# A change to a kernel

A Trainium2 kernel in raw Bass. Each change is traced through the code before it is run; then its result is given, and at the end why.

## The inputs

From the reference program:

~~~python
kernel_name = 'mk_xattn_ffn_d2_seqx_r2_33b522'
~~~

The reference program's inputs, by name, type and shape:

~~~text
x: float32 [2, 1024, 512]
ctx_1024: float32 [2, 2048, 512]
mask_BxS2_if0: int32 [2, 2048]
L0_xattn_Wq: float32 [512, 512]
L0_xattn_bq: float32 [512]
L0_xattn_Wk: float32 [512, 512]
L0_xattn_bk: float32 [512]
L0_xattn_Wv: float32 [512, 512]
L0_xattn_bv: float32 [512]
L0_xattn_Wo: float32 [512, 512]
L0_xattn_bo: float32 [512]
L0_ffn_W_qkv: float32 [512, 1536]
L0_ffn_b_qkv: float32 [1536]
L0_ffn_W_gate: float32 [512, 8]
L0_ffn_b_gate: float32 [8]
L0_ffn_W_experts: float32 [8, 512, 512]
L0_ffn_b_experts: float32 [8, 512]
L1_xattn_Wk: float32 [512, 512]
L1_xattn_bk: float32 [512]
L1_xattn_Wv: float32 [512, 512]
L1_xattn_bv: float32 [512]
L1_xattn_Wq: float32 [512, 512]
L1_xattn_bq: float32 [512]
L1_xattn_Woff: float32 [80, 512]
L1_xattn_boff: float32 [80]
L1_xattn_Wo: float32 [512, 512]
L1_xattn_bo: float32 [512]
L1_ffn_W_enc: float32 [512, 1024]
L1_ffn_b_enc: float32 [1024]
L1_ffn_W_s2c: float32 [1024, 64]
L1_ffn_b_s2c: float32 [64]
L1_ffn_Wr: float32 [64, 8]
L1_ffn_br: float32 [8]
L1_ffn_W1: float32 [8, 64, 512]
L1_ffn_b1: float32 [8, 512]
L1_ffn_W2: float32 [8, 512, 64]
L1_ffn_b2: float32 [8, 64]
L1_ffn_W_c2s: float32 [64, 1024]
L1_ffn_b_c2s: float32 [1024]
L1_ffn_W_dec: float32 [1024, 512]
L1_ffn_b_dec: float32 [512]
L1_ffn_ln_g: float32 [512]
L1_ffn_ln_b: float32 [512]
~~~

## The kernel

This version passes the check below. Parts that the changes do not touch are left out, as marked.

~~~python
from contextlib import ExitStack
import concourse.bass as bass
from concourse import mybir
F32 = mybir.dt.float32
F32R = mybir.dt.float32r
BF16 = mybir.dt.bfloat16
I32 = mybir.dt.int32
ALU = mybir.AluOpType
ACT = mybir.ActivationFunctionType
X = mybir.AxisListType.X
P = 128
B, S, T, D = 2, 1024, 2048, 512
H, HD = 16, 32
C = D // P
G = 512
TT = G // P
NK5 = 5
NS = H * NK5
# ... lines 19 to 21 left out
HID, MM, EH, E1 = 1024, 64, 512, 8
V1 = HD + 1
EPS = 1e-5
SCALE = float(HD) ** -0.5
class Steps:
    def __init__(self, eng, sem, per):
        self.eng, self.sem, self.per = eng, sem, per
    def begin(self, it):
        self.it, self.k = it, 0
    def did(self, ins):
        ins.then_inc(self.sem, 1)
        self.k += 1
        return ins
    def settle(self):
        self.eng.wait_ge(self.sem, self.it * self.per + self.k)
    def end(self):
        assert self.k == self.per, f"{self.k} steps, not {self.per}"
class Tools:
    def __init__(self, nc, ctx, tag):
        self.nc, self.ctx, self.tag, self.own = nc, ctx, tag, []
    def sb(self, name, shape, dt=F32):
        return self.ctx.enter_context(self.nc.sbuf_tensor(f"{self.tag}_{name}", shape, dt))
    def ps(self, name, shape, dt=F32):
        return self.ctx.enter_context(self.nc.psum_tensor(f"{self.tag}_{name}", shape, dt))
    def sem(self, name):
        self.own.append(self.nc.alloc_semaphore(f"{self.tag}_{name}"))
        return self.own[-1]
# ... lines 49 to 53 left out
    def retire(self):
        self.nc.clear_and_free_semaphores(self.own)
        self.nc.all_engine_barrier()
def row_of(vec, n):
    return bass.AP(vec.tensor, vec.offset, [[0, P], [1, n]])
def layer_norm(steps, eng, passed, x, out, stats, mv, rstd, TT=TT):
# ... lines 60 to 75 left out
    for _ in range(3):
# ... lines 77 to 80 left out
        steps.did(eng.scalar_tensor_tensor(out=y, in0=sq, scalar=1.5, in1=y, op0=ALU.add, op1=ALU.mult))
# ... lines 82 to 90 left out
        made = t.sem("made")
        passed = t.sems("passed", 4)
        block = t.block()
        @block.gpsimd
        def _(pool):
            pool.memset(ident[:, :], 0.0).then_inc(made, 1)
            pool.memset(identb[:, :], 0.0).then_inc(made, 1)
            pool.memset(ahead[:, :, :], 0.0).then_inc(made, 1)
            pool.wait_ge(made, 3)
            for m in (ident, identb):
                pool.affine_select(out=m[:, :], in_=m[:, :], compare_op=ALU.not_equal, fill=1.0, base=0,
                                   pattern=[[-1, P]], channel_multiplier=1).then_inc(made, 1)
            pool.affine_select(out=ahead[:, :, :], in_=ahead[:, :, :], compare_op=ALU.is_ge, fill=1.0, base=0,
                               pattern=[[-1, E0], [1, E0]], channel_multiplier=0).then_inc(made, 1)
            pool.wait_ge(made, 6)
# ... lines 106 to 120 left out
        mm = pe.matmul(out, ll, rh, start=False, stop=(c == n - 1))
    return mm
def project_context(nc, ctxT, wkT0, bk0, wvT0, bv0, wkT1, bk1, wvT1, bv1, k_hi, k_lo, v_ones, tables):
    NG = B * T // G
    W = (wkT0, wvT0, wkT1, wvT1)
    with ExitStack() as ctx:
# ... lines 127 to 130 left out
        rows = t.sb("rows", [P, 3, D])
        x = t.sb("x", [P, 2, C, G])
        xh, xl = t.sb("xh", [P, 2, C, G], F32R), t.sb("xl", [P, 2, C, G], F32R)
        kh, kl = t.sb("kh", [P, 2, C, G], F32R), t.sb("kl", [P, 2, C, G], F32R)
# ... lines 135 to 137 left out
        R = 8
# ... lines 139 to 141 left out
        full, free = t.sems("full", R), t.sems("free", R)
        hi_done, out_ready, kv_ready = t.sem("hi_done"), t.sem("out_ready"), t.sem("kv_ready")
        out_free, kv_free = t.sems("out_free", 2), t.sem("kv_free")
        stored, kv_stored, preset, zeroed, zeros_out = (t.sem(n) for n in ("stored", "kv_stored", "preset", "zeroed", "zeros_out"))
        N = 4 * TT
        passed = t.sems("passed", 4)
        block = t.block()
        @block.sync
        def _(sp):
            for i, src in enumerate(W):
                if i >= 2:
                    sp.wait_ge(x_lo[i % 2], i // 2)
                sp.dma_start(x[:, i % 2, :, :], src.rearrange("(c p) n -> p c n", p=P)).then_inc(x_in[i % 2], 16)
            sp.dma_start(bk0_c[:, :], bk0.rearrange("(c p) -> p c", p=P), allow_slow_non_contiguous=True).then_inc(b_in, 16)
            for i, src in enumerate((bv0, bk1, bv1)):
                sp.dma_start(rows[:, i, :], row_of(src, D)).then_inc(b_in, 16)
            xs = ctxT.rearrange("(c p) t -> p c t", p=P)
            with sp.Fori(0, NG // 2) as j:
                for u in range(2):
                    sp.wait_ge(x_lo[u], j + 2)
                    sp.sem_inc(passed[0], 1)
                    sp.dma_start(x[:, u, :, :], xs[:, :, bass.ds((2 * j + u) * G, G)]).then_inc(x_in[u], 16)
# ... lines 164 to 202 left out
        def _(act):
            split_weights(act, None)
            split_group(act, None, 0, 0)
            act.wait_ge(b_in, 16 * 4)
            def group(j, u):
                act.wait_ge(out_free[u], j + 1)
                for o in range(C):
                    act.wait_ge(full[o % R], (2 * j + u) * (N // R) + (o // R + 1))
                    act.activation(kh[:, u, o, :], bank[o % R][:, :], ACT.Identity,
                                   bias=bk0_c[:, o:o + 1]).then_inc(hi_done, 1)
                ahead(act, None, j, u)
            groups(act, group)
# ... lines 215 to 284 left out
def project_query(nc, x_dram, wqT, bq, ident, q_hi, q_lo):
    NG = B * S // G
# ... lines 287 to 291 left out
        ln = t.sb("ln", [P, 2, TT, D])
        lnh, lnl = t.sb("lnh", [P, C, G], F32R), t.sb("lnl", [P, C, G], F32R)
        stats, mv, rstd = t.sb("stats", [P, TT, 6]), t.sb("mv", [P, TT, 2]), t.sb("rstd", [P, 4, TT])
        qh, ql = t.sb("qh", [P, 2, C, G], F32R), t.sb("ql", [P, 2, C, G], F32R)
# ... lines 296 to 298 left out
        w_hi, w_lo = t.sem("w_hi"), t.sem("w_lo")
        dsem, ln_done, t_full, lnh_done, lnl_done = (t.sem(n) for n in ("dve_steps", "ln_done", "t_full", "lnh_done", "lnl_done"))
        q_full, hi_done, lo_done = t.sem("q_full"), t.sem("hi_done"), t.sem("lo_done")
        stored, out_free = t.sem("stored"), t.sem("out_free")
        passed = t.sem("passed")
        block = t.block()
        @block.sync
        def _(sp):
            xs = x_dram.rearrange("(n p) d -> p n d", p=P)
            sp.dma_start(x[0][:, :, :], xs[:, 0:TT, :]).then_inc(x_in[0], 16)
            sp.dma_start(w[:, :, :], wqT.rearrange("(c p) n -> p c n", p=P)).then_inc(w_in, 16)
            sp.dma_start(bq_c[:, :], bq.rearrange("(c p) -> p c", p=P), allow_slow_non_contiguous=True).then_inc(b_in, 16)
            for g in range(1, NG):
                sp.dma_start(x[g][:, :, :], xs[:, g * TT:(g + 1) * TT, :]).then_inc(x_in[g], 16)
# ... lines 313 to 340 left out
        def _(pe):
            pe.sem_inc(lo_done, 1)
            pe.wait_ge(w_lo, 1)
            with pe.Fori(0, NG // 2) as j:
                for u in range(2):
                    g = 2 * j + u
                    pe.wait_ge(ln_done, g + 1)
                    for c in range(C):
                        for n in range(TT):
                            mm = pe.transpose(tb[c][:, n * P:(n + 1) * P], ln[:, u, n, c * P:(c + 1) * P], ident[:, :])
                        mm.then_inc(t_full, 1)
                    pe.wait_ge(lnl_done, g * C + C)
                    pe.wait_ge(lo_done, g * C + 1)
                    for o in range(C):
                        r = slice(o * P, (o + 1) * P)
                        product(pe, qb[o][:, :], lambda c: (wh[:, c, r], wl[:, c, r]), lambda c: (lnh[:, c, :], lnl[:, c, :]),
                                C).then_inc(q_full, 1)
        @block.scalar
        def _(act):
            split(act, None, w[:, :, :], wh[:, :, :], wl[:, :, :], (w_in, 16), None, (w_hi, 1), w_lo)
            act.wait_ge(b_in, 16)
            for g in range(NG):
                for c in range(C):
                    act.wait_ge(t_full, g * C + c + 1)
                    act.copy(lnh[:, c, :], tb[c][:, :]).then_inc(lnh_done, 1)
                act.wait_ge(out_free, g + 1)
                for o in range(C):
                    act.wait_ge(q_full, g * C + o + 1)
                    act.activation(qh[:, g % 2, o, :], qb[o][:, :], ACT.Identity, bias=bq_c[:, o:o + 1]).then_inc(hi_done, 1)
        @block.gpsimd
        def _(pool):
            for _ in range(2):
                pool.sem_inc(out_free, 1)
            hi = q_hi.rearrange("(g c p) t -> g p c t", c=C, p=P)
            lo = q_lo.rearrange("(g c p) t -> g p c t", c=C, p=P)
            with pool.Fori(0, NG // 2) as j:
                for u in range(2):
                    g = 2 * j + u
                    pool.wait_ge(lo_done, g * C + (C + 1))
                    pool.sem_inc(passed, 1)
                    for dst, src in ((hi, qh), (lo, ql)):
                        pool.dma_start(dst[bass.ds(g, 1), :, :, :].rearrange("a p c t -> (a p) c t").bitcast(F32),
                                       src[:, u, :, :].bitcast(F32)).then_inc(stored, 16)
                    pool.wait_ge(stored, 32 * g + 32)
                    pool.sem_inc(out_free, 1)
class Samples:
    HS = H // 2
    SS = NS // 2
    def __init__(self, t, table, qp_dram, idx_dram, wt_dram, out, first, tiles, sums_on_pool=False, into=None):
        HS, SS = self.HS, self.SS
        self.sums_on_pool, self.into = sums_on_pool, into
        self.pool_steps, self.sums_done, self.a_done = t.sem("pool_steps"), t.sem("sums_done"), t.sem("a_done")
        self.table, self.drams, self.first, self.tiles = table, (qp_dram, idx_dram, wt_dram, out), first, tiles
        self.rows = [t.sb(f"rows{i}", [P, SS, 2 * PAIR]) for i in range(2)]
        self.idx = [t.sb(f"idx{i}", [P, SS], I32) for i in range(2)]
        self.wt = [t.sb(f"wt{i}", [P, SS, 2]) for i in range(2)]
        self.qp = [t.sb(f"qp{i}", [P, HS * HD]) for i in range(2)]
# ... lines 398 to 401 left out
        self.idx_in, self.qw_in, self.gathered = t.sems("idx_in", 2), t.sems("qw_in", 2), t.sems("gathered", 2)
        self.steps_sem, self.s_done, self.e_done = t.sem("sample_steps"), t.sem("s_done"), t.sem("e_done")
        self.o_done, self.o_free, self.stored = t.sems("so_done", 2), t.sems("so_free", 2), t.sems("so_stored", 2)
        self.passed = t.sem("samples_passed")
    def gather(self, pool):
        SS, W = self.SS, self.HS * HD
# ... lines 408 to 447 left out
        store(self.tiles - 1, 1)
# ... lines 449 to 454 stand in the diff
        self.load_qw(act, 0, 0)
    def load_idx(self, eng, j, u):
        SS = self.SS
        eng.dma_start(self.idx[u][:, :], self.drams[1][bass.ds((j + self.first) * P, P), u * SS:(u + 1) * SS]).then_inc(self.idx_in[u], 16)
    def load_qw(self, eng, j, u):
        qp_dram, _, wt_dram, _ = self.drams
        SS, W = self.SS, self.HS * HD
# ... lines 462 to 469 left out
        kv, _ = self.views(u)
# ... lines 471 to 490 left out
        kv, _ = self.views(u)
# ... lines 492 to 509 left out
        self.steps = Steps(dve, self.steps_sem, 8 if self.sums_on_pool else 16)
# ... lines 511 to 528 left out
    def weights(self, act, j, u):
        act.wait_ge(self.s_done, 2 * j + (u + 1))
        act.activation(self.s5[:, :, :], self.s5[:, :, :], ACT.Exp, scale=SCALE).then_inc(self.e_done, 1)
        if not (isinstance(j, int) and j == self.tiles - 1 and u == 1):
            self.load_qw(act, *((j, 1) if u == 0 else (j + 1, 0)))
        if not (isinstance(j, int) and j == self.tiles - 1):
            self.load_idx(act, j + 1, u)
    def output(self, dve, j, u):
# ... lines 537 to 546 left out
        else:
            if not self.into:
                dve.wait_ge(self.o_free[u], j + 1)
            o = self.into(j, u) if self.into else self.o[u][:, :]
            for h in (0, HS // 2):
                r = slice(h, h + HS // 2)
                go(dve.tensor_tensor(self.prod[:, :, :, :], kv[:, r, :, 1, :], a10[:, r, :, :].rearrange("p h k m -> p h (k m)")
                                     .unsqueeze(3).to_broadcast([P, HS // 2, 2 * NK5, HD]), ALU.mult))
                go(dve.tensor_reduce(o[:, h * HD:(h + HS // 2) * HD].rearrange("p (h d) -> p h d", h=HS // 2),
# ... lines 556 to 575 stand in the diff
    assert units[NK - 2] == [(2, 0)] and units[NK - 1] == [(2, 1), (2, 2)]
# ... lines 577 to 588 stand in the diff
        ps_b = [t.ps(f"ps_b{i}", [P, S]) for i in range(2)]
        ps_o = [t.ps(f"ps_o{i}", [P, HALF]) for i in range(2)]
        preset, loaded = t.sem("preset"), t.sems("loaded", HU)
        a_full, a_free, negm_done = t.sems("a_full", 2), t.sems("a_free", 2), t.sem("negm_done")
        b_full, exp_done, p_used = t.sems("b_full", 2), t.sems("exp_done", 2), t.sems("p_used", PR)
        o_full, oT_done, turned = t.sems("o_full", 2), t.sems("oT_done", 2), t.sems("turned", 2)
        o_done, o_free, o_out, inv_done = t.sems("o_done", 2), t.sems("o_free", 2), t.sems("o_out", 2), t.sem("inv_done")
        stored = t.sems("stored", 2)
# ... lines 597 to 603 stand in the diff
            qh = q_hi.rearrange("(b g r) t -> b r g t", b=B, g=QG)
            ql = q_lo.rearrange("(b g r) t -> b r g t", b=B, g=QG)
            kh = k_hi.rearrange("(b g r) t -> b r g t", b=B, g=KG)
            kl = k_lo.rearrange("(b g r) t -> b r g t", b=B, g=KG)
# ... lines 608 to 623 stand in the diff
                sp.sem_inc(o_out[i], 1)
            for i in range(2):
                sp.sem_inc(o_out[i], 1)
            for u in range(HU):
                load(batches[0], u, u)
            for nb, b in enumerate(batches):
                base = nb * (H // HU)
# ... lines 631 to 635 left out
                for u in range(HU):
                    k = store(b, H - HU + u, u, base + H // HU - 1)
# ... lines 638 to 643 stand in the diff
                return 0 if behind else None
            if smp:
                assert smp.tiles in (NH // HU - 1, NH // HU)
                return j if not behind or smp.tiles == NH // HU else None
        def turns(j, u, left, step, end):
            for s in range(R, NK):
                step(j, u, s, left)
            if left != 0:
                nj, nu = (j, u + 1) if u + 1 < HU else (j + 1, 0)
                for s in range(R):
                    step(nj, nu, s, None if left is None else left - 1)
            else:
                step(j, u, NK, 0)
            end(j, u)
# ... lines 658 to 663 stand in the diff
            for u in range(HU):
                turns(NH // HU - 1, u, HU - 1 - u, step, end)
        @block.tensor
        def _(pe):
            def unit(j, u, a):
# ... lines 669 to 678 left out
                else:
# ... lines 680 to 682 left out
                    for i in range(2):
                        if not isinstance(at, int) or at > 0:
                            pe.wait_ge(a_free[i], at)
# ... lines 686 to 688 left out
            def with_v(j, u, s):
                pe.wait_ge(exp_done[s % 2], (j * HU + u) * (NK // 2) + (s // 2 + 1))
                if s == 0:
# ... lines 692 to 698 stand in the diff
                n = j * HU + u
                if s == 0:
                    for i in range(2):
                        pe.wait_ge(a_free[i], n * (NA + 1) + (NA + 1))
                if s < NK:
# ... lines 704 to 711 stand in the diff
                            unit(j, u + ahead, a)
                if s > 0:
# ... lines 714 to 737 left out
        def _(act):
            def max_row(j, u):
                if u >= HU:
# ... lines 741 to 753 stand in the diff
                act.activation(p[s % PR][:, :], ps_b[s % 2][:, :], ACT.Exp, scale=SCALE).then_inc(exp_done[s % 2], 1)
                if (1, NA) in units[s] and (left is None or left >= 1):
# ... lines 756 to 769 left out
        def _(dve):
            def unit(j, u, a):
# ... lines 772 to 774 left out
                if a < NA:
                    for i in range(2):
                        dve.wait_ge(a_full[i], n * (NA + 1) + (a + 1))
                        dve.tensor_reduce(mx[:, a, i:i + 1], ps_a[i][:, :], X, ALU.max).then_inc(a_free[i], 1)
                else:
                    for i in range(2):
                        dve.wait_ge(a_free[i], n * (NA + 1) + NA)
# ... lines 782 to 791 stand in the diff
                            unit(j, u + ahead, a)
            def end(j, u):
# ... lines 794 to 799 stand in the diff
                dst = o[i][:, :, :].rearrange("p (a n) d -> p n a d", a=2)
                dve.tensor_tensor(dst, acc[:, :, :, 0:HD], inv[i][:, :, :, :].to_broadcast([P, NQ // 2, 2, HD]),
                                  ALU.mult).then_inc(o_done[i], 1)
                dve.wait_ge(o_done[i], j * 2 + (u // 2 + 1))
                dve.sem_inc(o_free[i], 1)
            for u in range(HU):
                dve.memset(kst[u][96:97, :].bitcast(F32), 1.0).then_inc(preset, 1)
            for i in range(2):
                dve.sem_inc(o_free[i], 1)
# ... lines 809 to 811 left out
            for a in range(EARLY):
                unit(0, 1, a)
# ... lines 814 to 820 stand in the diff
    own = prob.unsqueeze(3).to_broadcast([P, TT, E0, E0])
    steps.did(dve.tensor_tensor(gt, other, own, ALU.is_gt))
    steps.did(dve.tensor_tensor(eq, other, own, ALU.is_equal))
# ... lines 824 to 832 left out
def ffn_moe(nc, x_dram, attn, woT, bo, wqkv, bqkv, wg, bg, we, be, ident, ahead,
            q_hi, q_lo, k_hi, k_lo, v_ones, x_part, batch, samples=None):
    NG = S // G
    G0 = batch * NG
    KS = 4 + E0
    with ExitStack() as ctx:
# ... lines 839 to 845 left out
        rows = t.sb("rows", [P, 2, D])
# ... lines 847 to 850 left out
        acc = t.sb("acc", [P, TT, D])
        ln = ao
# ... lines 853 to 866 left out
        dsem, hi_done = t.sem("dve_steps"), t.sem("hi_done")
# ... lines 868 to 876 left out
        smp = Samples(t, *samples) if samples else None
        row = lambda k: k if k < 4 else k + 1
        block = t.block()
# ... lines 880 to 1031 left out
        def _(dve):
# ... lines 1033 to 1037 left out
            for g in range(NG):
                K0 = g * KS
                def sample(k):
                    if smp and k in SAMPLE_AT:
                        smp.scores(dve, *divmod(HALVES * g + SAMPLE_AT.index(k), 2))
                    if smp and k - 1 in SAMPLE_AT:
                        smp.output(dve, *divmod(HALVES * g + SAMPLE_AT.index(k - 1), 2))
# ... lines 1045 to 1123 left out
                steps.end()
        @block.gpsimd
# ... lines 1126 to 1138 stand in the diff
        mkf = t.sb("mkf", [P, T])
        length, neg_length, inv_length = (t.sb(n, [P, 1]) for n in ("length", "neg_length", "inv_length"))
        pos_i, head_i = t.sb("pos_i", [P, NG, F], I32), t.sb("head_i", [P, A], I32)
        pos, head = t.sb("pos", [P, A]), t.sb("head", [P, A])
        xas, xbs = ([t.sb(f"{n}{g}", [P, TT, D]) for g in range(NG)] for n in ("xa", "xb"))
        lns, xT, qps = [t.sb(f"ln{g}", [P, TT, D]) for g in range(NG)], t.sb("xT", [P, C, G]), [t.sb(f"qp{g}", [P, TT, D]) for g in range(NG)]
# ... lines 1145 to 1147 left out
        wt = t.sb("wt", [P, A, 2])
        idx = t.sb("idx", [P, A], I32)
        tb = [t.ps(f"tb{i}", [P, G]) for i in range(4)]
        m = [t.ps(f"m{i}", [P, G]) for i in range(4)]
        w_in, x_in, made = t.sem("w_in"), t.sems("x_in", NG), t.sem("made")
        mask_in, dsem, bsem = t.sem("mask_in"), t.sem("dve_steps"), t.sem("batch_steps")
        t_full, t_out = t.sems("t_full", 4), t.sems("t_out", 4)
        m_full, m_free = t.sems("m_full", 4), t.sems("m_free", 4)
        ln_done, qp_done, x2_done, idx_done, xT_free, stored = (
            t.sem(n) for n in ("ln_done", "qp_done", "x2_done", "idx_done", "xT_free", "stored"))
        TU = [3, 2, 2, 2]
        passed = t.sems("passed", 4)
        block = t.block()
        @block.sync
        def _(sp):
            xs = x_part.rearrange("(n p) d -> p n d", p=P)
            as_ = attn.rearrange("(n p) d -> p n d", p=P)
            def load(g):
                n = (G0 + g) * TT
                sp.dma_start(xas[g][:, :, :], xs[:, n:n + TT, :]).then_inc(x_in[g], 16)
                sp.dma_start(xbs[g][:, :, :], as_[:, n:n + TT, :]).then_inc(x_in[g], 16)
            sp.dma_start(mk[:, :], mask[batch:batch + 1, :].partition_broadcast(P).rearrange("p a t -> p (a t)")).then_inc(mask_in, 16)
            load(0)
            sp.dma_start(w_q[:, :, :], wqT.rearrange("(c p) n -> p c n", p=P)).then_inc(w_in, 16)
            sp.dma_start(w_off[:, :, :], woffT.rearrange("(c p) n -> p c n", p=P)).then_inc(w_in, 16)
            sp.dma_start(bq_r[:, :], row_of(bq, D)).then_inc(w_in, 16)
# ... lines 1174 to 1200 stand in the diff
                pe.sem_inc(m_free[k], 1)
                pe.sem_inc(t_out[k], 1)
            pe.wait_ge(ln_done, 1)
            pe.wait_ge(w_in, 64)
            for g in range(NG):
                ln, qp = lns[g], qps[g]
# ... lines 1207 to 1216 left out
                for n in range(TT):
                    pe.wait_ge(m_free[n], g + 1)
                    for c in range(C):
                        mm = pe.matmul(m[n][:, :], xT[:, c, n * P:(n + 1) * P], w_q[:, c, :], start=(c == 0), stop=(c == C - 1))
# ... lines 1221 to 1223 left out
                for n in range(TT):
                    for c in range(C):
                        mm = pe.matmul(tb[0][:, n * NS:(n + 1) * NS], xT[:, c, n * P:(n + 1) * P], w_off[:, c, :],
                                       start=(c == 0), stop=(c == C - 1))
                mm.then_inc(t_full[0], 1)
# ... lines 1229 to 1234 stand in the diff
                    if use == 1:
                        act.wait_ge(m_full[3], g + 1)
                    for c in range(C):
                        act.wait_ge(t_full[c], g * TU[c] + (use + 1))
                        act.copy(xT[:, c, :], tb[c][:, :]).then_inc(t_out[c], 1)
# ... lines 1240 to 1246 stand in the diff
                xa, xb = xas[g], xbs[g]
                dve.wait_ge(x_in[g], 32)
                for n in range(TT):
                    steps.did(dve.tensor_tensor(xa[:, n, :], xa[:, n, :], xb[:, n, :], ALU.add))
                steps.settle()
# ... lines 1252 to 1257 stand in the diff
                              ALU.add).then_inc(made, 1)
            dve.wait_ge(made, NG + 3)
# ... lines 1260 to 1312 left out
            go(dve.scalar_tensor_tensor(out=idx[:, :], in0=whole[:, :], scalar=float(PAIR), in1=head[:, :],
                                        op0=ALU.mult, op1=ALU.add))
            dve.sem_inc(idx_done, 1)
# ... lines 1316 to 1328 stand in the diff
    LAG = 2
    GATES = {5: (0, 1), 8: (2, 3)}
# ... lines 1331 to 1333 left out
    with ExitStack() as ctx:
# ... lines 1335 to 1337 left out
        w1_s, w2_s = t.sb("w1", [P, E1, EH], F32R), t.sb("w2", [P, E1, EH // P, MM])
        wc_s, wd_s = t.sb("wc", [P, HID]), t.sb("wd", [P, HC, D])
        be_c, bs_c, b1_c, bc_c = t.sb("be", [P, HC]), t.sb("bs", [P, 1]), t.sb("b1", [P, E1, EH // P]), t.sb("bc", [P, HC])
# ... lines 1341 to 1347 stand in the diff
        s_hi, s_lo = t.sb("s_hi", [P, G], F32R), t.sb("s_lo", [P, G], F32R)
        he = t.sb("he", [P, 8, G])
        gate, wide = ln, xT
# ... lines 1351 to 1357 left out
        wo_in, w_in, both_in, w_hi, w_lo, ca_in, acc_in, cb_used = (t.sem(n) for n in ("wo_in", "w_in", "both_in", "w_hi", "w_lo", "ca_in", "acc_in", "cb_used"))
        t_full, t_out = t.sems("t_full", 4), t.sems("t_out", 4)
        m_full, m_free = t.sems("m_full", 4), t.sems("m_free", 4)
# ... lines 1361 to 1367 stand in the diff
            return before + (o < TILES[g]) + r
        OUTP = -1
        assert EH == G
        staged = [he[:, 0:4, :], he[:, 4:8, :]]
        parts = [w1_s[:, 0:4, :], w1_s[:, 4:8, :]]
        block = t.block()
        @block.sync
        def _(sp):
# ... lines 1376 to 1412 left out
        def _(pe):
# ... lines 1414 to 1453 left out
            def spread_gate(g, pair):
# ... lines 1455 to 1457 left out
                for n in range(TILES[g]):
                    mm = pe.transpose(tb[b][:, n * P:(n + 1) * P], wide[:, n, pair * P:(pair + 1) * P], ident[:, :])
                mm.then_inc(t_full[b], 1)
            for g in range(NG):
# ... lines 1462 to 1468 stand in the diff
                    for u in range(2):
                        pe.wait_ge(smp.o_done[u], FIRST[g] - OLD + nt)
                    turn(g, cb[:, first:first + nt, :], 0)
# ... lines 1472 to 1510 left out
        def _(act):
            def turned(g, use):
                N = TILES[g] * P
                for c in range(C):
                    act.wait_ge(t_full[c], g * TU[c] + (use + 1))
                    act.copy(xT[:, c, 0:N], tb[c][:, 0:N]).then_inc(t_out[c], 1)
            def evac(g, row, o, dst, func, bias):
                N = TILES[g] * P
                act.wait_ge(m_full[o], used(g, o, row) + 1)
                act.activation(dst, m[o][:, 0:N], func, bias=bias).then_inc(m_free[o], 1)
# ... lines 1521 to 1527 stand in the diff
                act.copy(dst, src).then_inc(w_hi, 1)
            for g in range(NG):
                N = TILES[g] * P
# ... lines 1531 to 1540 left out
                for s in range(STEPS):
# ... lines 1542 to 1547 left out
                    if s == 1:
                        act.wait_ge(lg_done, g + 1)
                        act.activation(ex[:, 0:TILES[g], :], lg[:, 0:TILES[g], :], ACT.Exp).then_inc(ex_done, 1)
                    for q in GATES.get(s, ()):
                        act.wait_ge(t_full[q % 2], g * TU[q % 2] + (3 + q // 2 + 1))
                        act.copy(gate[:, q, 0:N], tb[q % 2][:, 0:N]).then_inc(t_out[q % 2], 1)
                    if s == 11:
                        sample(PAUSES[g][1])
# ... lines 1556 to 1562 stand in the diff
        def _(dve):
# ... lines 1564 to 1573 stand in the diff
                    smp.scores(dve, j, u)
# ... lines 1575 to 1580 stand in the diff
                dve.wait_ge(acc_in, 16 * g + 16)
                for n in range(nt):
                    steps.did(dve.tensor_tensor(acc[:, n, :], acc[:, n, :], rows[:, 0, :], ALU.add))
# ... lines 1584 to 1644 left out
                for n in range(nt):
                    steps.did(dve.scalar_tensor_tensor(out=acc[:, n, :], in0=ln[:, n, :], scalar=rstd[:, 2, n:n + 1],
# ... lines 1647 to 1656 stand in the diff
    q0h, q0l, q1h, q1l, k1h, k1l = (scratch(n, [B * S // G * D, G], F32R)
                                    for n in ("q0_hi", "q0_lo", "q1_hi", "q1_lo", "k1_hi", "k1_lo"))
    v0, v1 = scratch("v0", [B * T, H * V1]), scratch("v1", [B * S, H * V1])
    tables = [scratch(f"table{b}", [H * ROWS * PAIR]) for b in range(B)]
    att0, att1, x_part, x2, qp, cx = (scratch(n, [B * S, D]) for n in ("att0", "att1", "x_part", "x2", "qp", "cx"))
    idx, wt = scratch("idx", [B * S, NS], I32), scratch("wt", [B * S, NS * 2])
    with ExitStack() as ctx:
        ident = ctx.enter_context(nc.sbuf_tensor("ident", [P, P], F32))
        identb = ctx.enter_context(nc.sbuf_tensor("identb", [P, P], BF16))
        ahead = ctx.enter_context(nc.sbuf_tensor("ahead", [P, E0, E0], F32))
# ... lines 1667 to 1671 left out
        NT = S // P
        for b in range(B):
            along = lambda batch, first, tiles: (tables[batch], qp, idx, wt, cx, batch * NT + first, tiles)
            cross_along, moe_along, self_along = ((along(b - 1, 0, 4), along(b - 1, 4, 3), along(b - 1, 7, 1))
                                                  if b > 0 else (None, None, None))
            attention(nc, f"cross{b}", T, q0h, q0l, k0h, k0l, v0, ident, identb, att0, [b], cross_along)
# ... lines 1678 to 1691 stand in the diff
    import numpy as _np
    import concourse.bacc as _bacc
# ... lines 1694 to 1710 left out
~~~

## The check

Each version is built for the chip and then run in the instruction-level simulator with its race detector on. The run must end, and the outputs must be finite and agree with the reference within bounds. A version can fail by a data race, a semaphore race, a deadlock, NaN or inf, wrong values, a read of memory that it has not written, or a refusal by the build. The simulator fills memory that was never written with NaN and refuses most reads of bytes that still belong to an earlier tile.

## Change 1, to the kernel above

~~~diff
--- before.py
+++ after.py
@@ -449,6 +449,16 @@
         for u in range(2):
             if not self.into:
                 pool.wait_ge(self.stored[u], 16 * self.tiles)
+    def gather_halves(self, pool, halves):
+        for n in halves:
+            j, u = divmod(n, 2)
+            pool.wait_ge(self.idx_in[u], 16 * j + 16)
+            if j > 0:
+                pool.wait_ge(self.o_done[u], j)
+            pool.sem_inc(self.passed, 1)
+            for s in range(self.SS):
+                pool.indirect_dma_start(self.rows[u][:, s, :], None, self.table.rearrange("(n a) -> n a", a=1),
+                                        bass.IndirectOffsetOnAxis(self.idx[u][:, s:s + 1], 0)).then_inc(self.gathered[u], 16)
     def load_first(self, act):
         for u in range(2):
             self.load_idx(act, 0, u)
@@ -556,20 +566,24 @@
                                      self.prod[:, :, :, :].rearrange("p h s d -> p h d s"), X, ALU.add))
             dve.sem_inc(self.o_done[u], 1)
         self.steps.end()
-def attention(nc, tag, TK, q_hi, q_lo, k_hi, k_lo, v_ones, ident, identb, out, batches, samples=None):
-    NK = TK // P
+def attention(nc, tag, TK, q_hi, q_lo, k_hi, k_lo, v_ones, ident, identb, out, batches, samples=None, part=None, places=None,
+              late=None, late_halves=()):
+    QN = S if part is None else S // 2
+    KT = S // QN
+    NK = TK // P // KT
     QG, KG = S // G, TK // G
     WA = 1024
     NKC = TK // WA
-    NA = (S // P) * NKC
-    NQ = S // P
+    NQ = QN // P
+    NA = NQ * NKC
     HALF = S // 2
+    MAXW = QN // 2
     HU = 4
     NH = len(batches) * H
     PR = 4
-    R = 4
+    R = 4 if part is None else 2
     EARLY = 3
-    S_SCORES, S_WEIGHTS, S_OUT = (R + 1, R + 3, R + 5) if NK > 2 * R else (R + 1, R + 2, R + 3)
+    S_SCORES, S_WEIGHTS, S_OUT = (2, 2, 3) if part is not None else (R + 1, R + 3, R + 5) if NK > 2 * R else (R + 1, R + 2, R + 3)
     assert NA == NK
     units = [[(1, s + EARLY)] if s + EARLY <= NA else [(2, s + EARLY - NA - 1)] for s in range(NK)]
     units[NK - 1].append((2, EARLY - 1))
@@ -577,12 +591,13 @@
     with ExitStack() as ctx:
         t = Tools(nc, ctx, tag)
         kst = [t.sb(f"kst{i}", [P, TK], F32R) for i in range(HU)]
-        qst = [t.sb(f"qst{i}", [P, S], F32R) for i in range(HU)]
-        v = [t.sb(f"v{i}", [P, NK, V1]) for i in range(HU)]
+        qst = [t.sb(f"qst{i}", [P, QN], F32R) for i in range(HU)]
+        v = [t.sb(f"v{i}", [P, TK // P, V1]) for i in range(HU)]
         p = [t.sb(f"p{i}", [P, S]) for i in range(PR)]
         oT = [t.sb(f"oT{i}", [P, HALF]) for i in range(2)]
         o = [t.sb(f"o{i}", [P, NQ, HD]) for i in range(2)]
-        inv = [t.sb(f"inv{i}", [P, NQ // 2, 2, 1]) for i in range(2)]
+        inv = [t.sb(f"inv{i}", [P, HALF // P, 2, 1]) for i in range(2)]
+        both = [t.sb(f"both{i}", [P, HALF // P, V1]) for i in range(2)]
         mx = t.sb("mx", [P, NA, 2])
         negm = t.sb("negm", [P, NQ], BF16)
         ps_a = [t.ps(f"ps_a{i}", [P, WA // 2]) for i in range(2)]
@@ -597,7 +612,8 @@
         v_in = t.sems("v_in", HU)
         LOADS = 6
         passed = t.sems("passed", 4)
-        smp = Samples(t, *samples, sums_on_pool=True) if samples else None
+        smp = Samples(t, *samples, sums_on_pool=True) if samples else late
+        summed = t.sem("summed")
         block = t.block()
         @block.sync
         def _(sp):
@@ -608,16 +624,18 @@
             vs = v_ones.rearrange("(b n p) f -> b p n f", b=B, p=P)
             ov = out.rearrange("(b q p) d -> b p q d", b=B, p=P)
             def load(b, h, u):
-                for i, (part, full) in enumerate(((qh, qst), (qh, qst), (ql, qst), (kh, kst), (kl, kst), (kh, kst))):
+                for i, (src, full) in enumerate(((qh, qst), (qh, qst), (ql, qst), (kh, kst), (kl, kst), (kh, kst))):
                     r = HD * (i % 3)
                     dst = full[u][r:r + HD, :].rearrange("r (g t) -> r g t", t=G)
-                    sp.dma_start(dst.bitcast(F32), part[b, bass.ds(h * HD, HD), :, :].bitcast(F32)).then_inc(loaded[u], 16)
+                    groups = slice(0, KG) if i >= 3 else slice(0, QG) if part is None else slice(part, part + 1)
+                    sp.dma_start(dst.bitcast(F32), src[b, bass.ds(h * HD, HD), groups, :].bitcast(F32)).then_inc(loaded[u], 16)
                 sp.dma_start(v[u][:, :, :], vs[b, :, :, bass.ds(h * V1, V1)]).then_inc(v_in[u], 16)
             def store(b, h, u, use):
                 i, k = u % 2, use * 2 + (u // 2 + 1)
                 sp.wait_ge(o_done[i], k)
                 sp.sem_inc(passed[1], 1)
-                sp.dma_start(ov[b, :, :, bass.ds(h * HD, HD)], o[i][:, :, :]).then_inc(stored[i], 16)
+                mine = slice(0, NQ) if part is None else slice(part * NQ, (part + 1) * NQ)
+                sp.dma_start(ov[b, :, mine, bass.ds(h * HD, HD)], o[i][:, :, :]).then_inc(stored[i], 16)
                 return i, k
             def stored_out(i, k):
                 sp.wait_ge(stored[i], 16 * k)
@@ -638,6 +656,10 @@
                     if nb + 1 < len(batches):
                         load(batches[nb + 1], u, u)
                     stored_out(*k)
+        def half_at(j, u):
+            if places:
+                return divmod(places[j * HU + u], 2) if j * HU + u in places else None
+            return (tile_of(j), u // 2) if u % 2 == 1 and tile_of(j) is not None else None
         def tile_of(j):
             behind = isinstance(j, int) and j == NH // HU - 1
             if smp and smp.tiles == 1:
@@ -658,6 +680,10 @@
         def all_turns(eng, step, end):
             for s in range(R):
                 step(0, 0, s, None)
+            if part is not None:
+                for h in range(NH):
+                    turns(h // HU, h % HU, NH - 1 - h, step, end)
+                return
             with eng.Fori(0, NH // HU - 1) as j:
                 for u in range(HU):
                     turns(j, u, None, step, end)
@@ -692,7 +718,7 @@
                     pe.wait_ge(o_free[u % 2], j * 2 + (u // 2 + 1))
                     pe.wait_ge(v_in[u], 16 * j + 16)
                 for i in range(2):
-                    mm = pe.matmul(ps_o[u % 2][64 * i:64 * i + V1, :], v[u][:, s, :], p[s % PR][:, i * HALF:(i + 1) * HALF],
+                    mm = pe.matmul(ps_o[u % 2][64 * i:64 * i + V1, :], v[u][:, s if KT == 1 else 2 * s + i, :], p[s % PR][:, i * HALF:(i + 1) * HALF],
                                    start=(s == 0), stop=(s == NK - 1), skip_group_check=True)
                 mm.then_inc(p_used[s % PR], 1)
             def step(j, u, s, left):
@@ -704,8 +730,9 @@
                     if s >= 2 or not isinstance(n, int) or n > 0:
                         pe.wait_ge(exp_done[s % 2], n * (NK // 2) + s // 2)
                     for i in range(2):
-                        mm = pe.matmul(ps_b[s % 2][:, i * 512:(i + 1) * 512], kst[u][0:97, s * P:(s + 1) * P],
-                                       qst[u][0:97, i * 512:(i + 1) * 512], start=True, stop=True)
+                        key, q = (s * P, i * 512) if KT == 1 else ((2 * s + i) * P, 0)
+                        mm = pe.matmul(ps_b[s % 2][:, i * 512:(i + 1) * 512], kst[u][0:97, key:key + P],
+                                       qst[u][0:97, q:q + 512], start=True, stop=True)
                     mm.then_inc(b_full[s % 2], 1)
                     for ahead, a in units[s][:1]:
                         if left is None or ahead <= left:
@@ -741,13 +768,13 @@
                     j, u = j + 1, u - HU
                 for i in range(2):
                     act.wait_ge(a_full[i], (j * HU + u) * (NA + 1) + (NA + 1))
-                    act.copy(qst[u][96:97, i * HALF:(i + 1) * HALF], ps_a[i][0:1, :]).then_inc(a_free[i], 1)
+                    act.copy(qst[u][96:97, i * MAXW:(i + 1) * MAXW], ps_a[i][0:1, 0:MAXW]).then_inc(a_free[i], 1)
             def step(j, u, s, left):
                 n = j * HU + u
                 if s == NK:
                     return
-                if s == S_WEIGHTS and u % 2 == 1 and tile_of(j) is not None:
-                    smp.weights(act, tile_of(j), u // 2)
+                if smp and s == S_WEIGHTS and half_at(j, u):
+                    smp.weights(act, *half_at(j, u))
                 act.wait_ge(b_full[s % 2], n * (NK // 2) + (s // 2 + 1))
                 if s >= PR or not isinstance(n, int) or n > 0:
                     act.wait_ge(p_used[s % PR], n * (NK // PR) + s // PR)
@@ -782,10 +809,10 @@
                     dve.tensor_reduce(negm[:, :], mx[:, :, :].rearrange("p (q c) i -> p q (c i)", c=NKC), X, ALU.max,
                                       negate=True).then_inc(negm_done, 1)
             def step(j, u, s, left):
-                if s == S_SCORES and u % 2 == 1 and tile_of(j) is not None:
-                    smp.scores(dve, tile_of(j), u // 2)
-                if s == S_OUT and u % 2 == 1 and tile_of(j) is not None:
-                    smp.output(dve, tile_of(j), u // 2)
+                if smp and s == S_SCORES and half_at(j, u):
+                    smp.scores(dve, *half_at(j, u))
+                if smp and s == S_OUT and half_at(j, u):
+                    smp.output(dve, *half_at(j, u))
                 if s < NK:
                     for ahead, a in units[s]:
                         if left is None or ahead <= left:
@@ -794,6 +821,18 @@
                 i = u % 2
                 acc = ps_o[i][:, :].rearrange("p (n a d) -> p n a d", a=2, d=64)
                 dve.wait_ge(turned[i], j * 2 + (u // 2 + 1))
+                if KT == 2:
+                    dve.tensor_reduce(both[i][:, :, :], acc[:, :, :, 0:V1].rearrange("p n a d -> p n d a"), X,
+                                      ALU.add).then_inc(summed, 1)
+                    dve.wait_ge(summed, j * HU + (u + 1))
+                    dve.reciprocal(inv[i][:, :, 0, :], both[i][:, :, HD:V1]).then_inc(inv_done, 1)
+                    dve.wait_ge(inv_done, j * HU + (u + 1))
+                    dve.wait_ge(o_out[i], j * 2 + (u // 2 + 1))
+                    dve.tensor_tensor(o[i][:, :, :], both[i][:, :, 0:HD], inv[i][:, :, 0, :].to_broadcast([P, NQ, HD]),
+                                      ALU.mult).then_inc(o_done[i], 1)
+                    dve.wait_ge(o_done[i], j * 2 + (u // 2 + 1))
+                    dve.sem_inc(o_free[i], 1)
+                    return
                 dve.reciprocal(inv[i][:, :, :, :], acc[:, :, :, HD:V1]).then_inc(inv_done, 1)
                 dve.wait_ge(inv_done, j * HU + (u + 1))
                 dve.wait_ge(o_out[i], j * 2 + (u // 2 + 1))
@@ -814,7 +853,9 @@
             all_turns(dve, step, end)
         @block.gpsimd
         def _(pool):
-            if smp:
+            if late:
+                late.gather_halves(pool, late_halves)
+            elif smp:
                 smp.gather(pool)
 def top_two(steps, dve, prob, ahead, gt, eq, rank, sel, TT=TT):
     other = prob.unsqueeze(2).to_broadcast([P, TT, E0, E0])
@@ -1126,13 +1167,15 @@
         def _(pool):
             if smp:
                 smp.gather(pool)
-def sample_positions(nc, x_part, attn, mask, wqT, bq, woffT, boff, ident, x2, qp_dram, idx_dram, wt_dram, batch):
+def sample_positions(nc, x_part, attn, mask, wqT, bq, woffT, boff, ident, x2, qp_dram, idx_dram, wt_dram, batch, part=None,
+                     late=None, late_first=0, late_halves=(), late_done=()):
     F = TT * NS
-    NG = S // G
+    NG = S // G if part is None else 1
     A = NG * F
-    G0 = batch * NG
+    Q0 = 0 if part is None else part * G
+    G0 = batch * (S // G) + (part or 0)
     with ExitStack() as ctx:
-        t = Tools(nc, ctx, f"pos{batch}")
+        t = Tools(nc, ctx, f"pos{batch}" + ("" if part is None else "ab"[part]))
         w_q, w_off = t.sb("w_q", [P, C, D]), t.sb("w_off", [P, C, NS])
         bq_r, boff_r = t.sb("bq_r", [P, D]), t.sb("boff_r", [P, NS])
         mk = t.sb("mk", [P, T], I32)
@@ -1174,27 +1217,29 @@
             sp.dma_start(boff_r[:, :], row_of(boff, NS)).then_inc(w_in, 16)
             for g in range(1, NG):
                 load(g)
-        @block.gpsimd
-        def _(pool):
-            for g in range(NG):
-                pool.iota(pos_i[:, g, :], [[P, TT], [0, H], [1, NK5]], base=g * G + (-NK5 // 2),
-                          channel_multiplier=1).then_inc(made, 1)
-            pool.iota(head_i[:, :], [[0, NG * TT], [1, H], [0, NK5]], base=0, channel_multiplier=0).then_inc(made, 1)
             xd = x2.rearrange("(n p) d -> p n d", p=P)
             qd = qp_dram.rearrange("(n p) d -> p n d", p=P)
             idd = idx_dram.rearrange("(n p) d -> p n d", p=P)
             wd = wt_dram.rearrange("(n p) d -> p n d", p=P)
             for g in range(NG):
                 n = (G0 + g) * TT
-                pool.wait_ge(x2_done, g + 1)
-                pool.dma_start(xd[:, n:n + TT, :], xas[g][:, :, :]).then_inc(stored, 16)
-                pool.wait_ge(qp_done, g + 1)
-                pool.dma_start(qd[:, n:n + TT, :], qps[g][:, :, :]).then_inc(stored, 16)
+                sp.wait_ge(x2_done, g + 1)
+                sp.dma_start(xd[:, n:n + TT, :], xas[g][:, :, :]).then_inc(stored, 16)
+                sp.wait_ge(qp_done, g + 1)
+                sp.dma_start(qd[:, n:n + TT, :], qps[g][:, :, :]).then_inc(stored, 16)
             n, N = G0 * TT, NG * TT
-            pool.wait_ge(idx_done, 1)
-            pool.dma_start(idd[:, n:n + N, :], idx[:, :].rearrange("p (n s) -> p n s", n=N)).then_inc(stored, 16)
-            pool.dma_start(wd[:, n:n + N, :], wt[:, :, :].rearrange("p (n s) a -> p n (s a)", n=N)).then_inc(stored, 16)
-            pool.wait_ge(stored, 16 * (2 * NG + 2))
+            sp.wait_ge(idx_done, 1)
+            sp.dma_start(idd[:, n:n + N, :], idx[:, :].rearrange("p (n s) -> p n s", n=N)).then_inc(stored, 16)
+            sp.dma_start(wd[:, n:n + N, :], wt[:, :, :].rearrange("p (n s) a -> p n (s a)", n=N)).then_inc(stored, 16)
+            sp.wait_ge(stored, 16 * (2 * NG + 2))
+        @block.gpsimd
+        def _(pool):
+            for g in range(NG):
+                pool.iota(pos_i[:, g, :], [[P, TT], [0, H], [1, NK5]], base=Q0 + g * G + (-NK5 // 2),
+                          channel_multiplier=1).then_inc(made, 1)
+            pool.iota(head_i[:, :], [[0, NG * TT], [1, H], [0, NK5]], base=0, channel_multiplier=0).then_inc(made, 1)
+            if late:
+                late.gather_halves(pool, late_halves)
         @block.tensor
         def _(pe):
             for k in range(4):
@@ -1229,6 +1274,8 @@
         @block.scalar
         def _(act):
             act.sem_inc(xT_free, 1)
+            for n in late_done:
+                late.weights(act, *divmod(n, 2))
             with act.Fori(0, NG) as g:
                 act.wait_ge(xT_free, g + 1)
                 for use in range(2):
@@ -1240,7 +1287,7 @@
         @block.vector
         def _(dve):
             per_batch = Steps(dve, bsem, 5)
-            steps = Steps(dve, dsem, 84)
+            steps = Steps(dve, dsem, 30 * NG + 24)
             steps.begin(0)
             go = lambda ins: (steps.did(ins), steps.settle())
             for g in range(NG):
@@ -1252,6 +1299,9 @@
                 dve.sem_inc(x2_done, 1)
                 layer_norm(steps, dve, passed[3], xa, lns[g], stats, mv, rstd)
                 dve.sem_inc(ln_done, 1)
+            for n in late_done:
+                late.scores(dve, *divmod(n, 2))
+                late.output(dve, *divmod(n, 2))
             dve.wait_ge(made, NG + 1)
             dve.tensor_copy(pos[:, :], pos_i[:, :, :].rearrange("p g f -> p (g f)")).then_inc(made, 1)
             dve.tensor_scalar(head[:, :], head_i[:, :], float(ROWS * PAIR), float(2 * PAIR), ALU.mult,
@@ -1316,13 +1366,12 @@
             steps.end()
 def ffn_last(nc, x2, cx, woT, bo, w_enc, b_enc, w_s2c, b_s2c, wr, br, w1, b1, w2, b2, w_c2s, b_c2s,
              w_dec, b_dec, ln_g, ln_b, ident, ahead, out, samples):
-    TILES = (4, 4, 4, 2, 2)
+    FIRST, TILES = (0, 8, 4, 12, 15), (4, 4, 4, 3, 1)
     NG = len(TILES)
-    FIRST = [sum(TILES[:g]) for g in range(NG)]
     OLD = (B - 1) * S // P
-    assert sum(TILES) == B * S // P and OLD in FIRST
-    PAUSES = (((0,), (1,), (2,)), ((3,), (4,), (5,)), ((8,), (9,), (10,)), ((12,), (13,), ()), ((), (), ()))
-    AFTER = ((), (6, 7), (11,), (14, 15), ())
+    assert sum(TILES) == B * S // P
+    AHEAD = (4,)
+    PAUSES = (((5,), (6,), (7,)), ((8,), (9,), (10,)), ((11,), (12,), (13,)), ((14,), (), (15,)), ((), (), ()))
     HC = HID // P
     PAIRS = E1 // 2
     STEPS = PAIRS * (EH // P)
@@ -1341,7 +1390,7 @@
         b2_c = t.sb("b2", [P, PAIRS])
         rows = t.sb("rows", [P, 4, D])
         br_r = t.sb("br_r", [P, E1])
-        cb, acc, ln = t.sb("cb", [P, TT, D]), t.sb("acc", [P, TT, D]), t.sb("ln", [P, TT, D])
+        acc, ln = t.sb("acc", [P, TT, D]), t.sb("ln", [P, TT, D])
         xT, hT = t.sb("xT", [P, C, G]), t.sb("hT", [P, HC, G])
         contT = t.sb("contT", [MM, G])
         assert 2 * MM == P
@@ -1361,7 +1410,7 @@
         dsem, ln_done, lg_done, ex_done, gate_done, z_done, out_done, stored, he_used, cont_done, s_lo_done = (
             t.sem(n) for n in ("dve_steps", "ln_done", "lg_done", "ex_done", "gate_done", "z_done", "out_done", "stored", "he_used", "cont_done", "s_lo_done"))
         NW = 19
-        smp = Samples(t, *samples, into=lambda j, u: cb[:, j % TT, u * (D // 2):(u + 1) * (D // 2)])
+        smp, cb = samples
         ENC, EXP, BACK, DEC = 0, 2, 10, 12
         def used(g, o, r):
             before = sum(DEC + 2 * (o < n) for n in TILES[:g])
@@ -1462,7 +1511,7 @@
                 nt = TILES[g]
                 N = nt * P
                 if FIRST[g] < OLD:
-                    pe.wait_ge(ca_in, 16 * (g + 1))
+                    pe.wait_ge(ca_in, 16 * sum(f < OLD for f in FIRST[:g + 1]))
                     turn(g, ln, 0)
                 else:
                     first = (FIRST[g] - OLD) % TT
@@ -1521,7 +1570,7 @@
             def sample(halves):
                 for h in halves:
                     smp.weights(act, *divmod(h, 2))
-            smp.load_first(act)
+            sample(AHEAD)
             turned(0, 0)
             act.wait_ge(both_in, 16 * 2 * len(parts))
             for src, dst in zip(staged, parts):
@@ -1556,7 +1605,6 @@
                 for k in range(HC):
                     evac(g, BACK + k // 4, k % 4, hT[:, k, 0:N], ACT.Sigmoid, bc_c[:, k:k + 1])
                 sample(PAUSES[g][2])
-                sample(AFTER[g])
                 if g + 1 < NG:
                     turned(g + 1, 0)
         @block.vector
@@ -1564,10 +1612,6 @@
             steps = Steps(dve, dsem, 0)
             steps.begin(0)
             go = lambda ins: (steps.did(ins), steps.settle())
-            for i, (src, dst) in enumerate(zip(staged, parts)):
-                dve.wait_ge(w_hi, i + 1)
-                dve.tensor_tensor(dst[MM:P], src[MM:P], dst[MM:P].bitcast(F32), ALU.subtract).then_inc(w_lo, 1)
-            dve.wait_ge(wo_in, 32)
             def sample(halves):
                 for h in halves:
                     j, u = divmod(h, 2)
@@ -1575,6 +1619,11 @@
                     if j >= TT:
                         dve.wait_ge(cb_used, j // TT)
                     smp.output(dve, j, u)
+            sample(AHEAD)
+            for i, (src, dst) in enumerate(zip(staged, parts)):
+                dve.wait_ge(w_hi, i + 1)
+                dve.tensor_tensor(dst[MM:P], src[MM:P], dst[MM:P].bitcast(F32), ALU.subtract).then_inc(w_lo, 1)
+            dve.wait_ge(wo_in, 32)
             for g in range(NG):
                 nt = TILES[g]
                 N = nt * P
@@ -1647,10 +1696,9 @@
                                                        in1=acc[:, n, :], op0=ALU.mult, op1=ALU.add))
                 steps.settle()
                 dve.sem_inc(out_done, 1)
-                sample(AFTER[g])
         @block.gpsimd
         def _(pool):
-            smp.gather(pool)
+            smp.gather_halves(pool, range(AHEAD[-1] + 1, B * S // P))
 def program(nc, a, out):
     scratch = lambda name, shape, dt=F32: nc.dram_tensor(name, shape, dt).ap()
     k0h, k0l = (scratch(f"k0_{n}", [B * T // G * D, G], F32R) for n in ("hi", "lo"))
@@ -1678,14 +1726,28 @@
             ffn_moe(nc, x, att0, a["L0_xattn_WoT"], a["L0_xattn_bo"], a["L0_ffn_W_qkv"], a["L0_ffn_b_qkv"],
                     a["L0_ffn_W_gate"], a["L0_ffn_b_gate"], a["L0_ffn_W_experts"], a["L0_ffn_b_experts"], ident, ahead,
                     q1h, q1l, k1h, k1l, v1, x_part, b, moe_along)
-            attention(nc, f"self{b}", S, q1h, q1l, k1h, k1l, v1, ident, identb, att1, [b], self_along)
-            sample_positions(nc, x_part, att1, a["mask_BxS2_if0"], a["L1_xattn_WqT"], a["L1_xattn_bq"],
-                             a["L1_xattn_WoffT"], a["L1_xattn_boff"], ident, x2, qp, idx, wt, b)
+            positions = lambda **more: sample_positions(nc, x_part, att1, a["mask_BxS2_if0"], a["L1_xattn_WqT"],
+                                                        a["L1_xattn_bq"], a["L1_xattn_WoffT"], a["L1_xattn_boff"], ident, x2,
+                                                        qp, idx, wt, b, **more)
+            own = lambda tag, *rest, **more: attention(nc, f"self{tag}", S, q1h, q1l, k1h, k1l, v1, ident, identb, att1, [b],
+                                                       *rest, **more)
+            if b < B - 1:
+                own(b, self_along)
+                positions()
+                continue
+            own(f"{b}a", self_along, part=0, places={8: 0, 12: 1})
+            positions(part=0)
+        t = Tools(nc, ctx, "late")
+        cb = t.sb("cb", [P, TT, D])
+        late = Samples(t, *along(B - 1, 0, NT), into=lambda j, u: cb[:, j % TT, u * (D // 2):(u + 1) * (D // 2)])
+        own(f"{b}b", part=1, places={4: 0, 8: 1, 13: 2}, late=late, late_halves=range(0, 4))
+        positions(part=1, late=late, late_halves=range(4, 5), late_done=(3,))
         ffn_last(nc, x2, cx, a["L1_xattn_WoT"], a["L1_xattn_bo"], a["L1_ffn_W_enc"], a["L1_ffn_b_enc"],
                  a["L1_ffn_W_s2c"], a["L1_ffn_b_s2c"], a["L1_ffn_Wr"], a["L1_ffn_br"], a["L1_ffn_W1"],
                  a["L1_ffn_b1"], a["L1_ffn_W2"], a["L1_ffn_b2"].rearrange("e m -> (e m)"), a["L1_ffn_W_c2s"],
                  a["L1_ffn_b_c2s"], a["L1_ffn_W_dec"], a["L1_ffn_b_dec"], a["L1_ffn_ln_g"], a["L1_ffn_ln_b"],
-                 ident, ahead, out.rearrange("b s d -> (b s) d"), along(B - 1, 0, NT))
+                 ident, ahead, out.rearrange("b s d -> (b s) d"), (late, cb))
+        t.retire()
 _TURNED = ["L0_xattn_Wq", "L0_xattn_Wk", "L0_xattn_Wv", "L0_xattn_Wo", "L1_xattn_Wq", "L1_xattn_Wk", "L1_xattn_Wv",
            "L1_xattn_Woff", "L1_xattn_Wo"]
 def kernel(**inputs):
~~~

### Trace

1. Hunks in order.
- `Samples.gather_halves`: new Pool gather; touches `idx_in`, `o_done`, `passed`, `rows`, `gathered`.
- `attention`: `part` gives QN=512, KT=2; new NK, NA, NQ, MAXW, R and S_ constants; `qst`, `v`, `inv`, new `both`, new `summed`.
- Loader and store select `groups` and `mine`; `half_at` and `places` choose sample turns; `all_turns` is unrolled for a part.
- PE score and value matmuls take key tiles 2s and 2s+1; the max row copy uses MAXW; DVE `end` gains a KT==2 arm.
- `sample_positions`: one group per part, stores move from Pool to SP, late work is added, the step total becomes 30*NG+24.
- `ffn_last`: group order (0,8,4,12,15), new PAUSES, AHEAD, `cb` and `smp` from outside, `ca_in` count changed.
- `program`: batch 1 self-attention and positions split in two, with `late` shared across three blocks.

2. Constants for a part, TK=1024: NK = 1024/128/2 = 4, NKC=1, NQ=4, NA=4, so `assert NA == NK` holds. `units` gives s=0 (1,3); s=1 (1,4); s=2 (2,0); s=3 (2,1) plus (2,2). The assertion on units[2] and units[3] holds. For cross, NK=16, NQ=8, NKC=2, NA=16, and MAXW=512 as HALF was. No change there.

3. Do the matmul halves cover each key once? s=0 takes key tiles 0 and 1, s=3 takes 6 and 7, against queries 0:512. The output fills `ps_b[s % 2]` columns 0:512 and 512:1024, one bank each. `with_v` multiplies `v[u][:, 2 * s + i, :]` by `p` columns i*512, the same key tile. Outputs land on partitions 64*i to 64*i+32, separate quadrants, so the two `start=(s == 0)` matmuls do not clear each other's bits: the Trainium skill's PSUM page clears by bank and quadrant. Keys match.

4. Does the KT==2 `end` sum the right axes? `acc` is [P,4,2,64]; a=0 and a=1 are the even and odd key partial sums of the same queries. The reduce over `p n d a` gives [P,4,33] in `both[i]`. Its element 32 is the denominator. Shapes of `inv[i][:, :, 0, :]` and `both[..., HD:V1]` are both [P,4,1], and `o` is [P,4,32]. The Vector page warns that same-engine read-after-write needs a semaphore: `dve.wait_ge(summed, j * HU + (u + 1))` is 1, 2, ... 16, one increment per unit. `inv_done` covers the reciprocal. Reuse of `both[i]` two units later follows `wait_ge(o_done[i], ...)`, which also precedes `o_free`. Closed.

5. Counts for p and ps_b: `exp_done[s % 2]` is waited at n*2 + s//2; each parity gets 2 increments per unit. `p_used[s % PR]` at n*1; one per unit per slot. With n=1, s=0 the value is 1, met by unit 0's first value product. At n=15 it is 15. These fit.

6. Max row: queries are 4 tiles, two per bank if the hidden unit splits by NQ, and the copy takes 256 columns to `i * MAXW`, covering qst columns 0:512. The `a == NA` matmul lines are left out. Row 96 of kst is preset over its whole width. Loads: q dst is [32,1,512] from `slice(part, part + 1)`; k dst is [32,2,512]. Stores take tiles 0:4 or 4:8. `src` replaces the loop name, so `part` is not shadowed.

7. Turns: R=2. For h=0 `turns` runs steps 2,3, then 0,1 of unit 1 and `end`; for h=15, left=0 runs step NK. Is there a cycle at a sample turn? In unit 4, DVE does `scores` at step 2 first; Act's `weights` at step 2 waits for `s_done`; DVE's `output` at step 3 waits for the exp. DVE needs no Act step later than 2 before `scores`. No cycle. `half_at` returns (0,0), a non-empty tuple, hence true.

8. Late gather, first trips. Tile 0 indices are stored by `positions(part=0)`, whose SP waits for `stored` 64 (4 DMAs). `load_first` no longer stands in ffn_last; its call in attention's Act block would sit in left-out lines, as the earlier along samples also required it. Half 2 (1,0) waits `idx_in[0]` 32, issued by `weights(0,0)`, and `o_done[0]` 1. Half 3 waits `idx_in[1]` 32 from `weights(0,1)` at unit 8. Both occur within the block, so Pool ends.

9. Middle and last trips. In positions part 1, half 4 (2,0) waits `idx_in[0]` 48 from `weights(1,0)` at unit 13, and `o_done[0]` 2. Half 3 is consumed there; DVE needs only inputs before `late.scores`, so Act blocked on `s_done` is freed. `weights(1,1)` loads qw (2,0) and idx (2,1), tile 10, while SP writes tiles 12 to 15: disjoint. ffn_last gathers 5 to 15; half 6 waits `idx_in[0]` 64 from AHEAD's `weights(2,0)`; half 15 waits `idx_in[1]` 128 from `weights(6,1)`. Tiles 4 and up read indices stored by part 1 before that block ended. Is `rows[u]` overwritten early? `o_done[u]` >= j orders it after the previous output. Closed.

10. ffn_last groups. Tiles 8..11 need `o_done` 4: halves 5 to 7 fall in group 0's pauses. Group 3 needs 7: half 13 is in group 2. Group 4 needs 8: half 15 is in group 3's last pause, before Act's `turned(4, 0)`. Tile 4 writes cb[0] in group 1, after `cb_used` 1; group 1 is the cb turn, as group 2 was earlier. The increment is left out. Group 4 reads cb[3] from (15-8)%4. `ca_in`: g=0 gives 16, g=2 gives 32, two old groups. `used` takes TILES generically.

11. Positions: 30*2+24 = 84 matches the old constant; one group gives 54, resting on 30 steps being truly per group, whose lines are partly left out. `made`: iotas NG+1, then NG+3. Iota base is Q0, so part 1 begins at 512. SP stores HBM from SBUF with no cast, legal on that queue by the DMA page. The Act Fori runs once.

12. Space: late holds about 40 KiB of rows plus cb 8 KiB and small buffers; attention part 1 is about half of what cross used, and positions shrinks to one group. ffn_last had the same buffers inside. `late` semaphores are cleared only by the final `t.retire()`, after ffn_last.

13. No fault is established. The riskiest new access is the late gather into `rows[u]` across block boundaries, closed by `pool.wait_ge(self.o_done[u], j)` and `idx_in` at 16*j+16. The remaining exposure is the step total and unprinted group code. Forecast: it passes.

Verdict before the run: it passes the check (chance of passing: 79 in 100).

### Result

The version passed the check. It also gave the right result on a Trainium2 chip.

## Why change 1 passed

A near version deadlocked:

~~~text
DeadlockException: Deadlock detected!
simulate(): machine quiescent with 8 timeline(s) still parked — deadlock:
  Core 0: DVE waits for ACT, ACT waits for DVE.
  The program has branches, so an instruction said to be still to come may never run.
  Core 0: DVE is stuck at I-25106 (TensorTensor, kernel.py:1617): out_w_hi (Sem122) is 0 and must be >= 1. ACT I-24356 (TensorCopy, kernel.py:1577) would add 1, but comes 8 instructions after I-24343, where ACT is stuck; 1 more instruction would add to it.
[cut]
~~~

From that version to this one:

~~~diff
--- before.py
+++ after.py
@@ -1613,8 +1613,4 @@
             steps.begin(0)
             go = lambda ins: (steps.did(ins), steps.settle())
-            for i, (src, dst) in enumerate(zip(staged, parts)):
-                dve.wait_ge(w_hi, i + 1)
-                dve.tensor_tensor(dst[MM:P], src[MM:P], dst[MM:P].bitcast(F32), ALU.subtract).then_inc(w_lo, 1)
-            dve.wait_ge(wo_in, 32)
             def sample(halves):
                 for h in halves:
@@ -1625,4 +1621,8 @@
                     smp.output(dve, j, u)
             sample(AHEAD)
+            for i, (src, dst) in enumerate(zip(staged, parts)):
+                dve.wait_ge(w_hi, i + 1)
+                dve.tensor_tensor(dst[MM:P], src[MM:P], dst[MM:P].bitcast(F32), ALU.subtract).then_inc(w_lo, 1)
+            dve.wait_ge(wo_in, 32)
             for g in range(NG):
                 nt = TILES[g]
~~~

The easiest place to break is the start of `ffn_last`. Act now begins with `sample(AHEAD)`, so `smp.weights` for half 4 waits at `act.wait_ge(self.s_done, 2 * j + (u + 1))`, that is 5, which only DVE's `scores` supplies. Act's weight copies with `then_inc(w_hi, 1)` come after it.

The passing version puts DVE's own `sample(AHEAD)` before `dve.wait_ge(w_hi, i + 1)`. Half 4 was already gathered for in `positions(part=1, ...)`, so DVE needs no `w_hi` to score it. Its exponential then lets `output` finish, and both engines go on to the split.

The near version differs only in having the split loop and `dve.wait_ge(wo_in, 32)` before `sample(AHEAD)` on DVE. Its message shows DVE at the TensorTensor with `out_w_hi` 0, needing 1, and Act stuck 8 instructions before the TensorCopy that would add it. Act's stuck instruction is not described; it is likely the half-4 exponential waiting for `s_done`. The code decides the case: each engine runs its own stream in order, so two engines that exchange two handshakes must not each wait for the other's signal before giving the one that the other waits for. The message confirms the cycle. The version also ran right on the chip; the near version on a chip is not run.

The trace in hindsight. The forecast was reached without the deciding check. Step 9 tests this very handshake in the positions block ("Act blocked on s_done is freed") but for `ffn_last` only names "AHEAD's `weights(2,0)`"; step 10 counts pauses and never compares DVE's `sample(AHEAD)` with its `w_hi` wait. Step 13 puts the risk in `rows[u]`.

Among the steps resting on left-out lines or a guess: 6 (max-row matmul), 8 (the `load_first` call), 10 (the `cb_used` increment), 11 (30 steps per group) and 12 (the size of `rows`). The pass settles these for this build: 54 steps matched, the space sufficed and the cross-block gathers were ordered.

To carry over. When work that two engines hand back and forth is moved to the head of a block, compare its place on both queues with every other handshake between the same two engines there, such as `s_done` against `w_hi`.
